# Moving the first row normalisation's statistics from the Vector engine to the Scalar engine, beside the edge sort

A Trainium2 kernel in raw Bass, reviewed for correctness before it was run.

## The reference

~~~python
import numpy as np
import jax
import jax.numpy as jnp
def _softmax(x, axis=-1):
    return jax.nn.softmax(x, axis=axis)
def _gelu(x):
    return jax.nn.gelu(x, approximate=True)
def _silu(x):
    return jax.nn.silu(x)
def _sigmoid(x):
    return jax.nn.sigmoid(x)
def _layernorm(x, axis=-1, eps=1e-05):
    m = jnp.mean(x, axis=axis, keepdims=True)
    v = jnp.var(x, axis=axis, keepdims=True)
    return (x - m) / jnp.sqrt(v + eps)
def _scatter_add(tgt, idx, src, axis=0):
    return tgt.at[idx].add(src)
def _segment_sum(src, seg, n):
    return jax.ops.segment_sum(src, seg, n)
kernel_name = 'mk_gnn_ffn_d2_gnn_r8_ff85ed'
def setup_inputs(seed: int=0):
    np.random.seed(seed)
    _w = jnp.asarray
    def _rec_inputs():
        import jax
        import jax.numpy as jnp
        _gk = jax.random.key(seed)
        x = -0.0003713 + 1 * jax.random.normal(jax.random.fold_in(_gk, 1), (6250, 256), jnp.float32)
        src = jax.random.randint(jax.random.fold_in(_gk, 2), (100000,), 0, 6250, jnp.int32)
        dst = jax.random.randint(jax.random.fold_in(_gk, 3), (100000,), 0, 6250, jnp.int32)
        _o = jnp.argsort(dst, stable=True)
        src = src[_o]
        dst = dst[_o]
        edge_weight = jax.random.uniform(jax.random.fold_in(_gk, 13), (100000,), jnp.float32, 0.0, 0.03125)
        return (x, src, dst, edge_weight)
    x, src, dst, edge_weight = _rec_inputs()
    def _L0_gnn_setup():
        import jax, jax.numpy as jnp
        import numpy as np
        N = 6250
        E = 200000
        D = 256
        H = 256
        EPS = 1e-05
        def _gnn_layer(x, row, col, W, b, g, beta):
            n = x.shape[0]
            neigh = x[col]
            agg = jax.ops.segment_sum(neigh, row, num_segments=n)
            deg = jax.ops.segment_sum(jnp.ones((row.shape[0],), x.dtype), row, num_segments=n)
            deg = jnp.maximum(deg, 1.0)[:, None]
            h = (x + agg / deg) @ W.T + b
            mu = jnp.mean(h, axis=-1, keepdims=True)
            var = jnp.mean(jnp.square(h - mu), axis=-1, keepdims=True)
            hn = (h - mu) * jax.lax.rsqrt(var + EPS) * g + beta
            return jax.nn.silu(hn)
        key = jax.random.key(seed)
        ks = jax.random.split(key, 12)
        x = jax.random.normal(ks[0], (N, D), dtype=jnp.float32)
        edge_index = jax.random.randint(ks[1], (2, E), 0, N, dtype=jnp.int32)
        s0 = 1.0 / np.sqrt(D)
        s1 = 1.0 / np.sqrt(H)
        W0 = jax.random.uniform(ks[2], (H, D), jnp.float32, -s0, s0)
        b0 = jax.random.uniform(ks[3], (H,), jnp.float32, -s0, s0)
        g0 = jnp.ones((H,), jnp.float32)
        beta0 = jnp.zeros((H,), jnp.float32)
        W1 = jax.random.uniform(ks[4], (H, H), jnp.float32, -s1, s1)
        b1 = jax.random.uniform(ks[5], (H,), jnp.float32, -s1, s1)
        g1 = jnp.ones((H,), jnp.float32)
        beta1 = jnp.zeros((H,), jnp.float32)
        return {'x': x, 'edge_index': edge_index, 'W0': W0, 'b0': b0, 'g0': g0, 'beta0': beta0, 'W1': W1, 'b1': b1, 'g1': g1, 'beta1': beta1}
    _L0_gnn_all = _L0_gnn_setup()
    _L0_gnn_in = {k: v for k, v in _L0_gnn_all.items() if k in ('W0', 'b0', 'g0', 'beta0', 'W1', 'b1', 'g1', 'beta1')}
    del _L0_gnn_all
    def _L0_ffn_setup():
        import jax, jax.numpy as jnp
        import numpy as np
        TOP_K = 2
        LN_EPS = 1e-05
        key = jax.random.key(seed)
        ks = jax.random.split(key, 8)
        B, S, D, E, H = (16, 1024, 256, 8, 1024)
        x = jax.random.normal(ks[0], (B, S, D), dtype=jnp.float32)
        Wr = jax.random.normal(ks[1], (D, E), dtype=jnp.float32) * 0.1
        br = jnp.zeros((E,), dtype=jnp.float32)
        ln_g = jnp.ones((E, D), dtype=jnp.float32)
        ln_b = jnp.zeros((E, D), dtype=jnp.float32)
        W1 = jax.random.normal(ks[2], (E, D, H), dtype=jnp.float32) * (1.0 / np.sqrt(D))
        b1 = jnp.zeros((E, H), dtype=jnp.float32)
        W2 = jax.random.normal(ks[3], (E, H, D), dtype=jnp.float32) * (1.0 / np.sqrt(H))
        b2 = jnp.zeros((E, D), dtype=jnp.float32)
        return {'x': x, 'Wr': Wr, 'br': br, 'ln_g': ln_g, 'ln_b': ln_b, 'W1': W1, 'b1': b1, 'W2': W2, 'b2': b2}
    _L0_ffn_all = _L0_ffn_setup()
    _L0_ffn_in = {k: v for k, v in _L0_ffn_all.items() if k in ('Wr', 'br', 'ln_g', 'ln_b', 'W1', 'b1', 'W2', 'b2')}
    del _L0_ffn_all
    def _L1_gnn_setup():
        import jax, jax.numpy as jnp
        import numpy as np
        N_NODES = 12500
        N_EDGES = 400000
        HIDDEN = 256
        key = jax.random.key(seed)
        ks = jax.random.split(key, 6)
        node_states = jax.random.normal(ks[0], (N_NODES, HIDDEN), dtype=jnp.float32)
        edge_src = jax.random.randint(ks[1], (N_EDGES,), 0, N_NODES, dtype=jnp.int32)
        edge_dst = jax.random.randint(ks[2], (N_EDGES,), 0, N_NODES, dtype=jnp.int32)
        edge_weight = jax.random.uniform(ks[3], (N_EDGES,), dtype=jnp.float32) / 32.0
        scale = 1.0 / np.sqrt(HIDDEN)
        W_self = jax.random.normal(ks[4], (HIDDEN, HIDDEN), dtype=jnp.float32) * scale
        W_msg = jax.random.normal(ks[5], (HIDDEN, HIDDEN), dtype=jnp.float32) * scale
        b_self = jnp.zeros((HIDDEN,), dtype=jnp.float32)
        b_msg = jnp.zeros((HIDDEN,), dtype=jnp.float32)
        ln_gamma = jnp.ones((HIDDEN,), dtype=jnp.float32)
        ln_beta = jnp.zeros((HIDDEN,), dtype=jnp.float32)
        return {'node_states': node_states, 'edge_src': edge_src, 'edge_dst': edge_dst, 'edge_weight': edge_weight, 'W_self': W_self, 'b_self': b_self, 'W_msg': W_msg, 'b_msg': b_msg, 'ln_gamma': ln_gamma, 'ln_beta': ln_beta}
    _L1_gnn_all = _L1_gnn_setup()
    _L1_gnn_in = {k: v for k, v in _L1_gnn_all.items() if k in ('W_self', 'b_self', 'W_msg', 'b_msg', 'ln_gamma', 'ln_beta')}
    del _L1_gnn_all
    def _L1_ffn_setup():
        import jax, jax.numpy as jnp
        import numpy as np
        B, S, D = (8, 512, 256)
        H = 4 * D
        CAPACITY = 0.5
        key = jax.random.key(seed)
        ks = jax.random.split(key, 6)
        x = jax.random.normal(ks[0], (B, S, D), dtype=jnp.float32)
        attention_mask = jnp.zeros((B, 1, 1, S), dtype=jnp.float32)
        wr = jax.random.normal(ks[1], (D, 1), dtype=jnp.float32) * 0.02
        br = jnp.zeros((1,), dtype=jnp.float32)
        w1 = jax.random.normal(ks[2], (D, H), dtype=jnp.float32) * 0.02
        b1 = jnp.zeros((H,), dtype=jnp.float32)
        w2 = jax.random.normal(ks[3], (H, D), dtype=jnp.float32) * 0.02
        b2 = jnp.zeros((D,), dtype=jnp.float32)
        return {'x': x, 'attention_mask': attention_mask, 'wr': wr, 'br': br, 'w1': w1, 'b1': b1, 'w2': w2, 'b2': b2}
    _L1_ffn_all = _L1_ffn_setup()
    _L1_ffn_in = {k: v for k, v in _L1_ffn_all.items() if k in ('attention_mask', 'wr', 'br', 'w1', 'b1', 'w2', 'b2')}
    del _L1_ffn_all
    return {'x': x, 'src': src, 'dst': dst, 'edge_weight': edge_weight, 'L0_gnn_W0': _L0_gnn_in['W0'], 'L0_gnn_b0': _L0_gnn_in['b0'], 'L0_gnn_g0': _L0_gnn_in['g0'], 'L0_gnn_beta0': _L0_gnn_in['beta0'], 'L0_gnn_W1': _L0_gnn_in['W1'], 'L0_gnn_b1': _L0_gnn_in['b1'], 'L0_gnn_g1': _L0_gnn_in['g1'], 'L0_gnn_beta1': _L0_gnn_in['beta1'], 'L0_ffn_Wr': _L0_ffn_in['Wr'], 'L0_ffn_br': _L0_ffn_in['br'], 'L0_ffn_ln_g': _L0_ffn_in['ln_g'], 'L0_ffn_ln_b': _L0_ffn_in['ln_b'], 'L0_ffn_W1': _L0_ffn_in['W1'], 'L0_ffn_b1': _L0_ffn_in['b1'], 'L0_ffn_W2': _L0_ffn_in['W2'], 'L0_ffn_b2': _L0_ffn_in['b2'], 'L1_gnn_W_self': _L1_gnn_in['W_self'], 'L1_gnn_b_self': _L1_gnn_in['b_self'], 'L1_gnn_W_msg': _L1_gnn_in['W_msg'], 'L1_gnn_b_msg': _L1_gnn_in['b_msg'], 'L1_gnn_ln_gamma': _L1_gnn_in['ln_gamma'], 'L1_gnn_ln_beta': _L1_gnn_in['ln_beta'], 'L1_ffn_attention_mask': _L1_ffn_in['attention_mask'], 'L1_ffn_wr': _L1_ffn_in['wr'], 'L1_ffn_br': _L1_ffn_in['br'], 'L1_ffn_w1': _L1_ffn_in['w1'], 'L1_ffn_b1': _L1_ffn_in['b1'], 'L1_ffn_w2': _L1_ffn_in['w2'], 'L1_ffn_b2': _L1_ffn_in['b2']}
def reference(x, src, dst, edge_weight, L0_gnn_W0, L0_gnn_b0, L0_gnn_g0, L0_gnn_beta0, L0_gnn_W1, L0_gnn_b1, L0_gnn_g1, L0_gnn_beta1, L0_ffn_Wr, L0_ffn_br, L0_ffn_ln_g, L0_ffn_ln_b, L0_ffn_W1, L0_ffn_b1, L0_ffn_W2, L0_ffn_b2, L1_gnn_W_self, L1_gnn_b_self, L1_gnn_W_msg, L1_gnn_b_msg, L1_gnn_ln_gamma, L1_gnn_ln_beta, L1_ffn_attention_mask, L1_ffn_wr, L1_ffn_br, L1_ffn_w1, L1_ffn_b1, L1_ffn_w2, L1_ffn_b2):
    import jax
    import jax.numpy as jnp
    def _L0_gnn_ref(x, edge_index, W0, b0, g0, beta0, W1, b1, g1, beta1):
        import jax, jax.numpy as jnp
        import numpy as np
        N = 6250
        E = 200000
        D = 256
        H = 256
        EPS = 1e-05
        def _gnn_layer(x, row, col, W, b, g, beta):
            n = x.shape[0]
            neigh = x[col]
            agg = jax.ops.segment_sum(neigh, row, num_segments=n)
            deg = jax.ops.segment_sum(jnp.ones((row.shape[0],), x.dtype), row, num_segments=n)
            deg = jnp.maximum(deg, 1.0)[:, None]
            h = (x + agg / deg) @ W.T + b
            mu = jnp.mean(h, axis=-1, keepdims=True)
            var = jnp.mean(jnp.square(h - mu), axis=-1, keepdims=True)
            hn = (h - mu) * jax.lax.rsqrt(var + EPS) * g + beta
            return jax.nn.silu(hn)
        row, col = (edge_index[0], edge_index[1])
        x = _gnn_layer(x, row, col, W0, b0, g0, beta0)
        x = _gnn_layer(x, row, col, W1, b1, g1, beta1)
        return x
    def _L0_ffn_ref(x, Wr, br, ln_g, ln_b, W1, b1, W2, b2):
        import jax, jax.numpy as jnp
        import numpy as np
        TOP_K = 2
        LN_EPS = 1e-05
        B, S, D = x.shape
        N = B * S
        xt = x.reshape(N, D)
        logits = xt @ Wr + br
        probs = jax.nn.softmax(logits, axis=-1)
        top_p, top_idx = jax.lax.top_k(probs, TOP_K)
        weights = top_p / top_p.sum(axis=-1, keepdims=True)
        mu = xt.mean(axis=-1, keepdims=True)
        var = ((xt - mu) ** 2).mean(axis=-1, keepdims=True)
        xn = (xt - mu) * jax.lax.rsqrt(var + LN_EPS)
        xe = xn[None, :, :] * ln_g[:, None, :] + ln_b[:, None, :]
        h = jax.nn.gelu(jnp.einsum('end,edh->enh', xe, W1) + b1[:, None, :], approximate=False)
        y = jnp.einsum('enh,ehd->end', h, W2) + b2[:, None, :]
        y_tok = jnp.transpose(y, (1, 0, 2))
        sel = jnp.take_along_axis(y_tok, top_idx[:, :, None], axis=1)
        out = (weights[:, :, None] * sel).sum(axis=1)
        return out.reshape(B, S, D)
    def _L1_gnn_ref(node_states, edge_src, edge_dst, edge_weight, W_self, b_self, W_msg, b_msg, ln_gamma, ln_beta):
        import jax, jax.numpy as jnp
        import numpy as np
        N_NODES = 12500
        N_EDGES = 400000
        HIDDEN = 256
        n = node_states.shape[0]
        gathered = edge_weight[:, None] * node_states[edge_src]
        aggregate = jax.ops.segment_sum(gathered, edge_dst, num_segments=n)
        updated = node_states @ W_self.T + b_self + aggregate @ W_msg.T + b_msg
        mean = jnp.mean(updated, axis=-1, keepdims=True)
        var = jnp.var(updated, axis=-1, keepdims=True)
        normed = (updated - mean) * jax.lax.rsqrt(var + 1e-05) * ln_gamma + ln_beta
        return jax.nn.gelu(normed, approximate=False)
    def _L1_ffn_ref(x, attention_mask, wr, br, w1, b1, w2, b2):
        import jax, jax.numpy as jnp
        import numpy as np
        B, S, D = (8, 512, 256)
        H = 4 * D
        CAPACITY = 0.5
        b, s, d = x.shape
        weights = (jnp.einsum('bsd,do->bso', x, wr) + br)[..., 0]
        k = max(1, int(CAPACITY * s))
        kk = k - 1 if k > 1 else 1
        _, idx = jax.lax.top_k(weights, k)
        sel_idx = idx[:, :kk]
        sel = jnp.take_along_axis(x, sel_idx[:, :, None], axis=1)
        h = jax.nn.gelu(jnp.einsum('bkd,dh->bkh', sel, w1) + b1)
        y = jnp.einsum('bkh,hd->bkd', h, w2) + b2
        w_sel = jnp.take_along_axis(weights, sel_idx, axis=1)
        y = y * w_sel[..., None]
        batch_idx = jnp.arange(b)[:, None]
        processed = jnp.zeros_like(x).at[batch_idx, sel_idx].set(y)
        return processed + x
    edge_index = jnp.stack([src, dst])
    x = x + _L0_gnn_ref(_layernorm(x, axis=-1), edge_index, L0_gnn_W0, L0_gnn_b0, L0_gnn_g0, L0_gnn_beta0, L0_gnn_W1, L0_gnn_b1, L0_gnn_g1, L0_gnn_beta1)
    x = x + _L0_ffn_ref(_layernorm(x, axis=-1)[None], L0_ffn_Wr, L0_ffn_br, L0_ffn_ln_g, L0_ffn_ln_b, L0_ffn_W1, L0_ffn_b1, L0_ffn_W2, L0_ffn_b2)[0]
    x = x + _L1_gnn_ref(_layernorm(x, axis=-1), src, dst, edge_weight, L1_gnn_W_self, L1_gnn_b_self, L1_gnn_W_msg, L1_gnn_b_msg, L1_gnn_ln_gamma, L1_gnn_ln_beta)
    x = x + _L1_ffn_ref(_layernorm(x, axis=-1)[None], L1_ffn_attention_mask, L1_ffn_wr, L1_ffn_br, L1_ffn_w1, L1_ffn_b1, L1_ffn_w2, L1_ffn_b2)[0]
    return x
_drawn_inputs = setup_inputs
def setup_inputs(seed=0):
    import zlib
    import numpy as np
    out = dict(_drawn_inputs(seed))
    spreads = {'L0_gnn_g0': (1.0, 0.2),
     'L0_gnn_beta0': (0.0, 0.1),
     'L0_gnn_g1': (1.0, 0.2),
     'L0_gnn_beta1': (0.0, 0.1),
     'L0_ffn_br': (0.0, 0.1),
     'L0_ffn_ln_g': (1.0, 0.2),
     'L0_ffn_ln_b': (0.0, 0.1),
     'L0_ffn_b1': (0.0, 0.1),
     'L0_ffn_b2': (0.0, 0.1),
     'L1_gnn_b_self': (0.0, 0.1),
     'L1_gnn_b_msg': (0.0, 0.1),
     'L1_gnn_ln_gamma': (1.0, 0.2),
     'L1_gnn_ln_beta': (0.0, 0.1),
     'L1_ffn_b1': (0.0, 0.8),
     'L1_ffn_b2': (0.0, 0.8)}
    factors = {'edge_weight': 3.339, 'L1_ffn_wr': 5.769, 'L1_ffn_w1': 7.031, 'L1_ffn_w2': 6.492}
    for name, (base, spread) in spreads.items():
        noise = np.random.default_rng([zlib.crc32(name.encode()), seed]).standard_normal(out[name].shape)
        drawn = base * np.exp(spread * noise) if base else spread * noise
        out[name] = jnp.asarray(drawn.astype(out[name].dtype))
    for name, factor in factors.items():
        out[name] = (out[name] * factor).astype(out[name].dtype)
    return out
~~~

## The kernel before

This version passed the check below.

Parts that the change does not touch are left out, as marked.

~~~python
from contextlib import ExitStack
import numpy as np
import concourse.bass as bass
from concourse import mybir
ALU = mybir.AluOpType
ACT = mybir.ActivationFunctionType
AX = mybir.AxisListType.X
F32 = mybir.dt.float32
BF16 = mybir.dt.bfloat16
F16 = mybir.dt.float16
U16 = mybir.dt.uint16
I32 = mybir.dt.int32
P = 128
N = 6250
D = 256
KB = D // P
H = 1024
HB = H // P
NT = -(-N // P)
LAST = N - (NT - 1) * P
E = 100000
EC = 784
EROWS = E // EC
ETAIL = E - EROWS * EC
PAIR = 2
EU = 4
GROUPS = 7
LAG = 3
SU = GROUPS * EU
HALF, QUARTERS = 4, 4
CH = EC
PLAN = HALF * QUARTERS
SPLIT = 8
GC = CH // SPLIT
LAYERS = SPLIT // 2
SEGS = SPLIT * NT
BIG = CH // PAIR
PIECES = -(-(BIG + SEGS) // PLAN) * PLAN
COLUMNS = PAIR * PIECES
AHEAD = 2 * HALF * PAIR
REACH = GC // PAIR + NT
MID = EC // 2
EVEN = EROWS // 16 * 16
KEYBITS = 13
LOWBITS = 9
LOW = 1 << LOWBITS
EX = 8
TOP = 2
FT = 256
MOE_TILES = (TOP * N + EX * (FT - 1)) // FT
KEEP = N // 2 - 1
MOD_TILES = -(-KEEP // FT)
MOD_COLS = MOD_TILES * FT // P
EPS = 1e-5
ROUNDS, WAYS = 4, 15
U = 7
STEPS = NT // U
TWICE = 64 + NT
BATCH = 7
BATCHES = GC // BATCH
# ... lines 61 to 80 left out
def gate(eng, sem, value, passed):
    eng.wait_ge(sem, value)
    eng.sem_inc(passed, 1)
def rows(dram, t, n=P):
    return dram[t * P:t * P + n, :]
def tiles(dram, a, b):
    return dram[a * P:b * P, :].rearrange("(t p) d -> p t d", p=P)
class Program:
    def __init__(self, nc, ctx):
        self.nc, self.ctx, self.names, self.stage = nc, ctx, 0, ""
    def sb(self, name, shape, dt=F32, ctx=None):
        return (ctx or self.ctx).enter_context(self.nc.sbuf_tensor(self.stage + name, shape, dt))
    def ps(self, name, shape, ctx):
        return ctx.enter_context(self.nc.psum_tensor(self.stage + name, shape, F32))
    def sem(self, name, ctx):
        return self.nc.alloc_semaphore(self.stage + name)
def sort_edges_and_normalize(p, io, dram):
    nc = p.nc
    with ExitStack() as ctx:
        keys = p.sb("keys", [P, 2, EC], I32, ctx)
        key = [keys[:, k, :] for k in range(2)]
        weight = p.edge_weight[:, 0:EC]
        win_i = p.sb("win_i", [P, EC], I32, ctx)
        win = p.sb("win", [P, EC], F16, ctx)
        mask = p.sb("mask", [P, U, EC], F16, ctx)
        ones_row = p.plan[:, 0:GC // 2].bitcast(F16)
        ranks = p.sb("ranks", [P, 4, EC], F32, ctx)
        pos = ranks[:, 0, :]
        pos_i, lane, local = (ranks[:, k, :].bitcast(I32) for k in range(1, 4))
        running, base_i = ranks[:, 1, :], lane
        before = p.sb("before16", [P, P], F16, ctx)
        before_twice = p.plan[0:NT, GC:GC + TWICE].bitcast(F32)
        strip = p.sb("strip", [P, NT - 1 + TWICE], F16, ctx)
        chosen = p.sb("chosen", [TWICE, NT], F16, ctx)
        total = p.sb("total", [P, 2 * SPLIT], F32, ctx)
        full, start = (total[:, k * SPLIT:(k + 1) * SPLIT] for k in range(2))
        room = p.acc[:].rearrange("p t d -> p (t d)")
        used = 0
        def take(width):
            nonlocal used
            used += width
            return room[:, used - width:used]
        zero = take(4 * D)
        wload = take(4 * KB * D).rearrange("p (k b d) -> p k b d", k=4, b=KB)
        xb = p.xb
        norm = RowNorm(p, ctx, p.norm_end)
        spare = p.sb("spare", [P, U + 9], F32, ctx)
        base = take(EC // 2).bitcast(F16)
        hot = lambda ap: ap.rearrange("p (c m) -> p c m", c=BATCH)
        in_ranks = ranks[:].rearrange("p k c -> p (k c)")
        lane_hot = [[hot(take(BATCH * P)) for slot in range(2)],
                    [hot(in_ranks[:, slot * BATCH * P:(slot + 1) * BATCH * P]) for slot in range(2)]]
        col_hot = [[hot(take(BATCH * GC)) for slot in range(2)] for k in range(2)]
        in_mask = mask[:].rearrange("p u c -> p (u c)").bitcast(F32)
        values = [[take(BATCH * GC) for slot in range(2)],
                  [in_mask[:, 0:2 * BATCH * GC], keys[:].bitcast(F32).rearrange("p k c -> p (k c)")[:, 0:2 * BATCH * GC]]]
        edge_lane, edge_col = [p.rec1[:, 0, :], take(EC)], [p.rec1[:, 1, :], take(EC)]
        edge_rec = [p.edge_row[:].bitcast(F32), take(EC)]
        placed = [p.ps(f"placed{k}", [P, 2, 512], ctx) for k in range(2)]
        counted = p.ps("counted", [P, 2, 512], ctx)
        small = p.ps("small", [P, 512], ctx)
        psw = [p.ps("psw", [P, 512], ctx), counted[:, 1, :]]
        s = lambda name: p.sem(name, ctx)
        s_const, s_keys0, s_keys1, s_keyfill = s("s_const"), s("s_keys0"), s("s_keys1"), s("s_keyfill")
        s_dve = s("s_dve")
        s_zero, s_xpad, s_x, s_xnout = s("s_zero"), s("s_xpad"), s("s_x"), s("s_xnout")
        s_wload, s_wT, s_wcopied = s("s_wload"), s("s_wT"), s("s_wcopied")
        s_pool, s_small = s("s_pool"), s("s_small")
        s_lane, s_col, s_placed, s_whole = (
            [s(f"{name}{k}") for k in range(2)] for name in ("s_lane", "s_col", "s_placed", "s_whole"))
        s_value, s_scaled = s("s_value"), s("s_scaled")
        s_seen, s_tools, s_mask, s_counted, s_full, s_excl, s_base, s_again, s_rank, s_pos = (
            s(n) for n in ("s_seen", "s_tools", "s_mask", "s_counted", "s_full", "s_excl", "s_base", "s_again", "s_rank",
                           "s_pos"))
        block = ctx.enter_context(nc.Block())
        weights = [io["L0_gnn_W0"], io["L0_gnn_W1"], io["L1_gnn_W_self"], io["L1_gnn_W_msg"]]
        slots, turns = [t[:, :, 0:MID] for t in (placed[0], placed[1], counted)], (0, 1, 2, 0, 1, 2, 1)
        group_out = [[placed[k][:, h, 0:(k + 1) * GC] for h in range(2)] for k in range(2)]
        PER = 2 * BATCHES
        def columns_at(i, h, b):
            return bass.ds(2 * GC * i + GC * h + BATCH * b, BATCH)
        def wide(ap, width):
            return ap.unsqueeze(2).to_broadcast([P, BATCH, width])
        def scaled(k, slot, n):
            return values[k][slot].rearrange("p (c f m) -> p c f m", c=BATCH, f=k + 1)[:, :, n, :]
        AHEAD = 2
        @block.gpsimd
        def _(pool):
            c = Chain(pool, s_pool)
            c.done(nc.gpsimd.memset(p.ident[:], 0.0))
            c.done(nc.gpsimd.memset(p.before[:], 1.0))
            c.done(nc.gpsimd.memset(p.upto[:], 1.0))
            c.done(nc.gpsimd.iota(p.iota[:], [[1, P]], base=0, channel_multiplier=0,
                                  allow_small_or_imprecise_dtypes=True))
            c.settle()
            nc.gpsimd.affine_select(out=p.ident[:], in_=p.ident[:], compare_op=ALU.not_equal, fill=1.0, base=0,
                                    pattern=[[-1, P]], channel_multiplier=1).then_inc(s_const, 1)
            nc.gpsimd.affine_select(out=p.before[:], in_=p.before[:], compare_op=ALU.is_gt, fill=0.0, base=0,
                                    pattern=[[1, P]], channel_multiplier=-1).then_inc(s_const, 1)
            nc.gpsimd.affine_select(out=p.upto[:], in_=p.upto[:], compare_op=ALU.is_ge, fill=0.0, base=0,
                                    pattern=[[1, P]], channel_multiplier=-1).then_inc(s_const, 1)
            nc.gpsimd.iota(p.chunk_no[:], [[1, PIECES]], base=0, channel_multiplier=0,
                           allow_small_or_imprecise_dtypes=True).then_inc(s_const, 1)
            nc.gpsimd.iota(p.part_no[:], [[0, 1]], base=0, channel_multiplier=1,
                           allow_small_or_imprecise_dtypes=True).then_inc(s_const, 1)
            nc.gpsimd.iota(p.node_no[:], [[P, NT]], base=0, channel_multiplier=1,
                           allow_small_or_imprecise_dtypes=True).then_inc(s_const, 1)
            with pool.Fori(0, LAYERS) as i:
                for h in range(2):
                    for b in range(BATCHES):
                        slot, n, at = b % 2, PER * i + BATCHES * h + b, columns_at(i, h, b)
                        pool.wait_ge(s_col[0], n + 1)
                        nc.gpsimd.tensor_tensor(scaled(0, slot, 0), col_hot[0][slot], wide(edge_rec[0][:, at], GC),
                                                ALU.mult).then_inc(s_value, 1)
        @block.scalar
        def _(act):
            for k in range(4):
                act.dma_start(wload[:, k, :, :], weights[k].rearrange("(b p) d -> p b d", p=P)).then_inc(s_wload, 16)
            for k in range(4):
                for kb in range(KB):
                    n = k * KB + kb
                    act.wait_ge(s_wT, n + 1)
                    nc.scalar.activation(p.wT[:, k, kb, :], psw[n % 2][:, 0:D], ACT.Copy).then_inc(s_wcopied, 1)
            norm.root(act)
            norm.apply_rest(act, xb, xb)
            def whole(i, h):
                at = bass.ds(2 * GC * i + GC * h, GC)
                for k, out in enumerate((p.edge_local[:, at], p.rec1[:, :, at])):
                    act.wait_ge(s_placed[k], 2 + PER * i + BATCHES * (h + 1))
                    source = group_out[k][h].rearrange("p (f c) -> p f c", f=2) if k else group_out[k][h]
                    nc.scalar.activation(out, source, ACT.Copy).then_inc(s_whole[k], 1)
            def weigh(i, h, b):
                slot, n = b % 2, PER * i + BATCHES * h + b
                act.wait_ge(s_col[1], n + 1)
                for j in range(BATCH):
                    at = bass.ds(2 * GC * i + GC * h + BATCH * b + j, 1)
                    for f, value in enumerate((edge_rec[1], weight)):
                        last = nc.scalar.activation(scaled(1, slot, f)[:, j, :], col_hot[1][slot][:, j, :], ACT.Copy,
                                                    scale=value[:, at])
                last.then_inc(s_scaled, 1)
            with act.Fori(0, LAYERS) as i:
                for h in range(2):
                    for b in range(BATCHES):
                        weigh(i, h, b)
                    whole(i, h)
        @block.sync
        def _(sp):
            def load(out, source, sem):
                for a, b in ((0, EVEN), (EVEN, EROWS)):
                    sp.dma_start(out[a:b, :], source[a * EC:b * EC].rearrange("(p c) -> p c", c=EC)).then_inc(sem, 16)
                sp.dma_start(out[EROWS:EROWS + 1, 0:ETAIL],
                             source[EROWS * EC:E].rearrange("(a c) -> a c", a=1)).then_inc(sem, 16)
            sp.wait_ge(s_keyfill, 1)
            load(key[0], io["src"], s_keys0)
            sp.wait_ge(s_keyfill, 2)
            load(key[1], io["dst"], s_keys1)
            sp.wait_ge(s_keyfill, 3)
            load(weight, io["edge_weight"], s_keys1)
            sp.wait_ge(s_xpad, 1)
            sp.dma_start(xb[:, 0:NT - 1, :], tiles(io["x"], 0, NT - 1)).then_inc(s_x, 16)
            sp.dma_start(xb[0:LAST, NT - 1, :], rows(io["x"], NT - 1, LAST)).then_inc(s_x, 16)
            sp.wait_ge(s_zero, 1)
            zeros = 0
            for name in ("moe_in", "moe_out"):
                flat = dram[name].rearrange("(g r) d -> g (r d)", r=4)
                total = flat.shape[0]
                first = 0 if name.endswith("in") else total - P // 4
                for g in range(first, total, P):
                    n = min(P, total - g)
                    sp.dma_start(flat[g:g + n, :], zero[0:n, :]).then_inc(s_zero, 16)
                    zeros += 1
            send_steps(sp, norm.made(), dram["xn"], xb, s_xnout)
            sp.wait_ge(s_xnout, 16 * STEPS)
            small = 0
            with nc.allow_non_contiguous_dma("small parameters"):
                for dst, source in p.small:
                    sp.dma_start(dst, source).then_inc(s_small, 16)
                    small += 1
            sp.wait_ge(s_small, 16 * small)
            sp.wait_ge(s_zero, 1 + 16 * zeros)
        @block.tensor
        def _(pe):
            def place():
                with pe.Fori(0, LAYERS) as i:
                    for h in range(2):
                        for k in range(2):
                            pe.wait_ge(s_whole[k], 2 * i + h + 1)
                        for b in range(BATCHES):
                            slot, n = b % 2, PER * i + BATCHES * h + b
                            for k in range(2):
                                pe.wait_ge(s_lane[k], n + 1)
                                pe.wait_ge(s_scaled if k else s_value, n + 1)
                                rhs = values[k][slot].rearrange("p (c m) -> p c m", c=BATCH)
                                for j in range(BATCH):
                                    mm = nc.tensor.matmul(group_out[k][h], lane_hot[k][slot][:, j, :], rhs[:, j, :],
                                                          start=(b == 0 and j == 0),
                                                          stop=(b == BATCHES - 1 and j == BATCH - 1))
                                mm.then_inc(s_placed[k], 1)
            def count(k):
# ... lines 280 to 321 left out
        def _(dve):
            c = Chain(dve, s_dve)
            M = TWICE
# ... lines 325 to 405 left out
            nc.vector.memset(weight, 0.0).then_inc(s_keyfill, 1)
            nc.vector.memset(xb[:, NT - 1, :], 0.0).then_inc(s_xpad, 1)
            nc.vector.memset(zero, 0.0).then_inc(s_zero, 1)
            c.done(nc.vector.memset(p.ones[:], 1.0))
# ... lines 410 to 412 left out
            c.done(nc.vector.memset(chosen[:], 0.0))
            c.done(nc.vector.memset(before_twice, 0.0))
            c.settle()
            for k in (NT - 1, M - 1):
                c.done(nc.vector.memset(strip[:, k:k + 1], 1.0))
            for k in range(U):
                nc.vector.memset(spare[:, k:k + 1], 0.0).then_inc(s_counted, 1)
            for k in range(2):
                for h in range(2):
                    nc.vector.memset(spare[:, U + 2 * h + k:U + 2 * h + k + 1], 0.0).then_inc(s_placed[k], 1)
                    nc.vector.memset(spare[:, U + 4 + 2 * h + k:U + 4 + 2 * h + k + 1], 0.0).then_inc(s_whole[k], 1)
            nc.vector.memset(spare[:, U + 8:U + 9], 0.0).then_inc(s_pos, 1)
            dve.wait_ge(s_const, 6)
            c.done(nc.vector.tensor_copy(before[:], p.before[:]))
            for a in (0, M - NT):
                c.done(nc.vector.tensor_copy(before_twice[:, a:a + NT], p.before[0:NT, 0:NT]))
            c.done(nc.vector.tensor_copy(chosen[0:NT, :], p.ident[0:NT, 0:NT]))
            c.done(nc.vector.tensor_scalar(chosen[M - NT:M, :], p.ident[M - NT:M, M - NT:M], float(LOW), None, ALU.mult))
            c.settle()
            nc.vector.memset(spare[:, 0:1], 0.0).then_inc(s_tools, 1)
            dve.wait_ge(s_keys0, 48)
            dve.wait_ge(s_keys1, 96)
            for k in range(2):
                records(k)
                count(k)
                rank(k)
                places(k)
            dve.wait_ge(s_x, 32)
            with dve.Fori(0, STEPS) as i:
                for u in range(U):
                    norm.take(flat(xb[:, bass.ds(U * i + u, 1), :]), U * i + u).then_inc(s_dve, 1)
            c.n += NT
            c.settle()
            norm.finish(dve, c)
            norm.apply(dve, xb, xb)
            place()
class RowNorm:
    def __init__(self, p, ctx, room=None):
        self.p = p
        tag = f"n{p.names}"
        p.names += 1
        sizes = {"stats": [P, NT, 6], "mean": [P, NT], "half": [P, NT], "var": [P, NT], "rstd": [P, NT], "shift": [P, NT]}
        self.stats, self.mean, self.half, self.var, self.rstd, self.shift = room.rooms if room else (
            p.sb(tag + name, size, F32, ctx) for name, size in sizes.items())
        self.rooms = (self.stats, self.mean, self.half, self.var, self.rstd, self.shift)
        self.s_var = p.sem(tag + "s_var", ctx)
        self.s_std = p.sem(tag + "s_std", ctx)
        self.s_shift, self.s_by_dve, self.s_by_act = (p.sem(tag + x, ctx) for x in ("s_shift", "s_by_dve", "s_by_act"))
    def take(self, row, t):
        return self.p.nc.vector.bn_stats(self.stats[:, bass.ds(t, 1), :].rearrange("p a s -> p (a s)"), row)
    def finish(self, dve, c, part=0, t=slice(0, NT), shift=False):
        v, st = self.p.nc.vector, self.stats[:, t, :]
        mean, half, var, rstd = (x[:, t] for x in (self.mean, self.half, self.var, self.rstd))
        c.done(v.tensor_tensor(mean, st[:, :, 1], st[:, :, 4], ALU.add))
        c.done(v.tensor_tensor(half, st[:, :, 1], st[:, :, 4], ALU.subtract))
        c.done(v.tensor_tensor(var, st[:, :, 2], st[:, :, 5], ALU.add))
        c.settle()
        c.done(v.tensor_scalar(mean, mean, 0.5, None, ALU.mult))
        c.done(v.tensor_tensor(half, half, half, ALU.mult))
        c.done(v.tensor_scalar(var, var, 4.0 / D, None, ALU.mult))
        c.settle()
        c.link(v.tensor_tensor(var, var, half, ALU.add))
        v.tensor_scalar(var, var, 0.25, None, ALU.mult).then_inc(self.s_var, 1)
        dve.wait_ge(self.s_std, part + 1)
        c.link(v.reciprocal(rstd, rstd))
        if shift:
            v.scalar_tensor_tensor(out=self.shift[:, t], in0=mean, scalar=-1.0, in1=rstd,
                                   op0=ALU.mult, op1=ALU.mult).then_inc(self.s_shift, 1)
    def apply_part(self, act, buf, out, part, t0, t1):
        act.wait_ge(self.s_shift, part + 1)
        for t in range(t0, t1):
            self.p.nc.scalar.activation(out[:, t, :], buf[:, t, 0:D], ACT.Identity, bias=self.shift[:, t:t + 1],
                                        scale=self.rstd[:, t:t + 1]).then_inc(self.s_by_act, 1)
    BY_DVE = 4
    def apply(self, dve, buf, out):
        v = self.p.nc.vector
        v.scalar_tensor_tensor(out=self.shift[:], in0=self.mean[:], scalar=-1.0, in1=self.rstd[:],
                               op0=ALU.mult, op1=ALU.mult).then_inc(self.s_shift, 1)
        with dve.Fori(0, STEPS) as i:
            for u in range(self.BY_DVE):
                t = bass.ds(U * i + u, 1)
                v.tensor_scalar(flat(out[:, t, :]), flat(buf[:, t, 0:D]), self.mean[:, t], self.rstd[:, t],
                                ALU.subtract, ALU.mult).then_inc(self.s_by_dve, 1)
    def apply_rest(self, act, buf, out):
        act.wait_ge(self.s_shift, 1)
        with act.Fori(0, STEPS) as i:
            for u in range(self.BY_DVE, U):
                t = bass.ds(U * i + u, 1)
                self.p.nc.scalar.activation(flat(out[:, t, :]), flat(buf[:, t, 0:D]), ACT.Identity,
                                            bias=self.shift[:, t], scale=self.rstd[:, t]).then_inc(self.s_by_act, 1)
    def made(self):
        return [(self.s_by_dve, self.BY_DVE), (self.s_by_act, U - self.BY_DVE)]
    def root(self, act, part=0, t=slice(0, NT)):
        act.wait_ge(self.s_var, part + 1)
        self.p.nc.scalar.activation(self.rstd[:, t], self.var[:, t], ACT.Sqrt, bias=self.p.eps[:, 0:1]).then_inc(self.s_std, 1)
def flat(ap):
    return ap.rearrange("p a d -> p (a d)")
def send_steps(sp, made, dram, buf, sem):
    with sp.Fori(0, STEPS) as i:
        for counted, per in made:
            sp.wait_ge(counted, per * i + per)
        sp.dma_start(dram[bass.ds(P * U * i, P * U), :].rearrange("(t p) d -> p t d", p=P),
                     buf[:, bass.ds(U * i, U), 0:D]).then_inc(sem, 16)
class Binning:
    def __init__(self, p, ctx, bins, chunks):
# ... lines 518 to 536 left out
    def products(self, pe, k, count, s_count):
# ... lines 538 to 550 left out
        last.then_inc(self.s_row, 1)
    def starts(self, dve, c, k, shift, chunk):
        p, nc, B = self.p, self.p.nc, self.bins
        c.done(nc.vector.memset(self.onesb[:], 1.0))
# ... lines 555 to 582 left out
def sum_over_edges(p, source, order, weighted, fresh, own=None, centre=()):
    nc, v = p.nc, p.nc.vector
    with ExitStack() as ctx:
# ... lines 586 to 617 left out
        if fresh:
            room = p.acc[:].rearrange("p t d -> p (t d)")
            at = 0
            M = TWICE
            def take(width, of=P):
                nonlocal at
                at += width
# ... lines 625 to 659 left out
        STEPE = PIECES // PLAN
# ... lines 661 to 687 left out
        def _(act):
            if fresh:
                for k in range(fields):
                    act.wait_ge(s_turned, k + 1)
                    for n in range(2):
                        nc.scalar.activation(dense_flip[k][:, 512 * n:512 * (n + 1)], banks[2 * k + n][0:GC, :],
                                             ACT.Copy).then_inc(s_kept_flip, 1)
                def clear(a, b):
                    nc.scalar.activation(room[:, a:b], p.eps[:].to_broadcast([P, b - a]), ACT.Copy,
                                         scale=0.0).then_inc(s_zeroed, 1)
                clear(0, early)
                clear(at, NT * (D + 1))
# ... lines 700 to 703 left out
            for n, columns_of in enumerate(centre):
                nc.scalar.activation(columns_of, columns_of, ACT.Copy, accum_out=middle[:, n:n + 1]).then_inc(s_totals, 1)
            if centre:
                act.wait_ge(s_totals, len(centre))
                nc.scalar.activation(middle[:], middle[:], ACT.Copy, scale=-1.0 / D).then_inc(s_middle, 1)
                act.wait_ge(s_middle, 1)
            for n, columns_of in enumerate(centre):
                nc.scalar.activation(columns_of, columns_of, ACT.Identity, bias=middle[:, n:n + 1]).then_inc(s_centred, 1)
            if centre:
                act.wait_ge(s_centred, len(centre))
            def step(t, q):
                rows_of = flat(p.xb[:, bass.ds(t, 1), :])
                nc.scalar.activation(own_row[:, q, :], rows_of, ACT.Copy).then_inc(s_put, 1)
                act.wait_ge(s_flip, t + 1)
                nc.scalar.activation(own_flip[:, q, :], ps_flip[q][:, 0:D], ACT.Copy).then_inc(s_copied, 1)
                gate(act, s_own, t + 1, s_taken)
                nc.scalar.activation(rows_of, ps_own[q][:, 0:D], ACT.Copy).then_inc(s_kept, 1)
            if own is not None:
                over_steps(act, step)
# ... lines 723 to 810 left out
        def _(dve):
# ... lines 812 to 818 left out
            def segments(c):
                L = LAYERS
# ... lines 821 to 922 left out
            TURN = HALF * PAIR
            def build(half, c, built):
                out = onehot[:, half * TURN:(half + 1) * TURN, :]
                if weighted:
                    v.tensor_copy(now[:, half, 0, :], p.edge_local[:, bass.ds(c, TURN)]).then_inc(s_built, 1)
                    v.tensor_copy(now[:, half, 1, :], p.edge_weight[:, bass.ds(c, TURN)]).then_inc(s_built, 1)
                    dve.wait_ge(s_built, 2 * built)
                    for j in range(TURN):
# ... lines 931 to 971 left out
BANK = [0, 1, 2, 0, 1, 2, 3]
class Project:
    def __init__(self, p, ctx, rhs, cols, put, take, then):
        self.p, self.rhs, self.cols, self.put, self.take, self.then = p, rhs, cols, put, take, then
        n = len(rhs)
# ... lines 977 to 991 left out
    PUT, FLIP = 4, 2
    def dve(self, dve, c):
# ... lines 994 to 1002 left out
        def tile(t, u, more):
# ... lines 1004 to 1008 left out
            dve.wait_ge(self.s_out, t + 1)
            self.take(t, self.ps_out[BANK[u]]).then_inc(self.s_taken, 1)
            if more >= self.PUT:
                put(t + self.PUT, (u + self.PUT) % U)
# ... lines 1013 to 1042 left out
    def act(self, act):
        nc, n = self.p.nc, len(self.rhs)
        for k in range(3):
            nc.scalar.activation(self.spare[:, 3 + k:4 + k], self.p.eps[:], ACT.Copy).then_inc(self.s_copied, 1)
        def tile(t, u, more):
            act.wait_ge(self.s_flip, t + 1)
            nc.scalar.activation(self.flip[:, u, :], self.ps_flip[BANK[u]][:, 0:n * D], ACT.Copy).then_inc(self.s_copied, 1)
        self.steps(act, tile)
def last_index(pool, value):
# ... lines 1052 to 1054 left out
BANKS, FLIPS, PUTS = 4, 2, 4
SCALE_LAG, ACTIVE_LAG, SUM_LAG = 9, 10, 12
def gnn_dense(p, wk, mean_of_edges, row_bias, gamma, beta, func, residual, copy, left=None, shift=True):
    nc, v = p.nc, p.nc.vector
    with ExitStack() as ctx:
# ... lines 1060 to 1107 left out
        def _(act):
            def keep(t):
                act.wait_ge(s_flip, t + 1)
                if t >= U:
                    act.wait_ge(s_out, t - U + 1)
                nc.scalar.activation(flip[:, t % U, :], ps_flip[t % BANKS][:, 0:D], ACT.Copy).then_inc(s_copied, 1)
            for t in range(FLIPS):
                keep(t)
            for n in range(NT + ACTIVE_LAG):
                if n + FLIPS < NT:
                    keep(n + FLIPS)
                if n < NT:
                    act.wait_ge(s_out, n + 1)
                    if n >= 2:
                        act.wait_ge(s_square, n - 1)
                    nc.scalar.activation(squares[:, n % 2, :], ps_out[n % BANKS][:, 0:D], ACT.Square, scale=1.0 / 16,
                                         accum_out=std[:, n:n + 1]).then_inc(s_square, 1)
                if at_step(n, ACTIVE_LAG):
                    t = n - ACTIVE_LAG
# ... lines 1127 to 1134 left out
                if n < NT and n % U == U - 1:
                    act.wait_ge(s_square, n + 1)
                    nc.scalar.activation(std[:, group(n // U)], std[:, group(n // U)], ACT.Sqrt,
                                         bias=p.eps[:, 0:1]).then_inc(s_std, 1)
            if residual is not None:
                norm2.root(act)
                if left is None:
                    norm2.apply_rest(act, p.acc, p.xb)
                elif shift:
                    act.wait_ge(norm2.s_shift, 1)
        @block.vector
        def _(dve):
# ... lines 1147 to 1150 left out
            def put(t):
                if t >= U:
                    dve.wait_ge(s_flip, t - U + 1)
                v.scalar_tensor_tensor(out=mixed[:, t % U, :], in0=p.acc[:, t, 0:D], scalar=deg[:, t:t + 1],
                                       in1=p.xb[:, t, :], op0=ALU.mult, op1=ALU.add).then_inc(s_put, 1)
            if mean_of_edges:
                for t in range(PUTS):
                    put(t)
            for n in range(NT + (SCALE_LAG if residual is None else SUM_LAG)):
                if n < NT:
                    dve.wait_ge(s_square, n + 1)
                    v.tensor_tensor(p.acc[:, n, 0:D], ps_out[n % BANKS][:, 0:D], gamma[:], ALU.mult).then_inc(s_taken, 1)
                    if mean_of_edges and n + PUTS < NT:
                        put(n + PUTS)
                if at_step(n, SCALE_LAG):
                    t = n - SCALE_LAG
                    if t % U == 0:
                        dve.wait_ge(s_std, t // U + 1)
                        v.reciprocal(std[:, group(t // U)], std[:, group(t // U)]).then_inc(s_rstd, 1)
                        dve.wait_ge(s_rstd, t // U + 1)
                        dve.wait_ge(s_taken, t + U)
# ... lines 1172 to 1190 left out
        if residual is None:
            @block.sync
            def _(sp):
                send_steps(sp, [(s_active, U)], copy, p.xb, s_copy)
                sp.wait_ge(s_copy, 16 * STEPS)
        else:
            @block.sync
# ... lines 1198 to 1203 left out
def route_to_experts(p):
    nc, v = p.nc, p.nc.vector
    with ExitStack() as outer:
        logits = p.sb("r_logits", [P, NT, EX], F32, outer)
        with ExitStack() as ctx:
# ... lines 1209 to 1219 left out
            def _(pe):
# ... lines 1221 to 1230 left out
                for kb in range(KB):
                    last = nc.tensor.matmul(ps_out[3][:, 0:P], p.ones[:], columns_in[:, kb, :], start=(kb == 0),
                                            stop=(kb == KB - 1))
                last.then_inc(s_total, 1)
                for t in range(NT):
                    if t + 2 < NT:
# ... lines 1237 to 1247 left out
            def _(act):
                norm.root(act, 1)
                for t in range(NT):
                    act.wait_ge(s_flip, t + 1)
                    if t >= U:
                        act.wait_ge(s_out, t - U + 1)
                    nc.scalar.activation(flip[:, t % U, :], ps_flip[t % 4][:, 0:D], ACT.Copy).then_inc(s_copied, 1)
            @block.vector
            def _(dve):
# ... lines 1257 to 1265 left out
                c.link(v.tensor_tensor(norm.var[:], norm.var[:], norm.rstd[:], ALU.mult))
                v.tensor_tensor(norm.var[:], norm.var[:], norm.rstd[:], ALU.mult).then_inc(norm.s_var, 1)
                dve.wait_ge(s_total, 1)
                c.settle()
                v.tensor_tensor(base[:], wide(norm.shift[:]), across(ps_out[3][:, 0:EX]), ALU.mult).then_inc(s_base, 1)
                dve.wait_ge(s_base, 1)
                c.link(v.tensor_tensor(base[:], base[:], across(p.br[:]), ALU.add))
                for t in range(NT):
                    dve.wait_ge(s_out, t + 1)
                    v.scalar_tensor_tensor(out=logits[:, t, :], in0=ps_out[t % 4][:, 0:EX], scalar=scale[:, t:t + 1],
                                           in1=base[:, t, :], op0=ALU.mult, op1=ALU.add).then_inc(s_taken, 1)
                dve.wait_ge(norm.s_std, 2)
                c.link(v.reciprocal(norm.rstd[:], norm.rstd[:]))
                c.link(v.tensor_tensor(norm.rstd[:], norm.rstd[:], scale[:], ALU.mult))
# ... lines 1280 to 1348 left out
def dispatch(p, into, places, choices):
    nc = p.nc
    with ExitStack() as ctx:
# ... lines 1352 to 1361 left out
        def _(pool):
            limit = last_index(pool, places - 1)
            for t in range(NT):
# ... lines 1365 to 1367 left out
                else:
                    pool.wait_ge(norm.s_by_act, (U - norm.BY_DVE) * i + u - norm.BY_DVE + 1)
                for k in range(choices):
                    pool.indirect_dma_start(into[0:places, :], bass.IndirectOffsetOnAxis(ap=p.place_i[:, k, t:t + 1], axis=0),
# ... lines 1372 to 1374 left out
def combine(p, source, choices, share, norm, sent, normed):
    nc, v = p.nc, p.nc.vector
    with ExitStack() as ctx:
# ... lines 1378 to 1401 left out
        def _(sp):
            for i in range(STEPS):
                t = slice(U * i, U * i + U)
                sp.wait_ge(s_used, U * i + U)
                sp.dma_start(tiles(sent, U * i, U * i + U), p.acc[:, t, 0:D]).then_inc(s_sent, 16)
                sp.wait_ge(norm.s_by_act, U * i + U)
                sp.dma_start(tiles(normed, U * i, U * i + U), p.xb[:, t, :]).then_inc(s_sent, 16)
            sp.wait_ge(s_sent, 16 * 2 * STEPS)
        @block.gpsimd
        def _(pool):
# ... lines 1412 to 1423 left out
def ffn(p, source, result, count, weights, experts, func):
    nc, v = p.nc, p.nc.vector
    W1, W2, b1, b2 = weights
    with ExitStack() as ctx:
# ... lines 1428 to 1451 left out
        UPS = HB // 2
# ... lines 1453 to 1463 left out
        def _(sp):
# ... lines 1465 to 1468 left out
            def load_x(t, k):
                sp.dma_start(xin[:, k, :, :], at(x_dram, t)).then_inc(s_x[k], 16)
            def plan(t, n):
                _, values = nc.values_load_multi_w_load_instructions(
# ... lines 1473 to 1522 left out
        def _(pe):
            def flip(t, k, uses):
                pe.wait_ge(s_x[k], 16 * uses + 16)
                for blk in range(2):
                    for kb in range(KB):
# ... lines 1528 to 1572 left out
        def _(act):
            def tile(t, k, uses, left):
                if experts:
                    e = expert(act, t)
                for j in range(HB):
                    bias = flat(b1[:, bass.ds(e, 1), j:j + 1]) if experts else b1[:, j:j + 1]
                    if j % 2 == 0:
                        act.wait_ge(s_up, UPS * t + j // 2 + 1)
                    nc.scalar.activation(hT[:, k, j, :], ps_h[j // 2][:, j % 2, :], func, bias=bias).then_inc(s_act, 1)
            over_tiles(act, tile)
        @block.vector
        def _(dve):
# ... lines 1585 to 1598 left out
            def tile(t, k, uses, left):
# ... lines 1600 to 1606 left out
                for blk in range(2):
                    bias = flat(b2[:, bass.ds(e, 1), :]) if experts else b2[:]
                    v.tensor_tensor(y[:, k, blk, :], ps_y[k][:, blk, :], bias, ALU.add).then_inc(s_y, 1)
            over_tiles(dve, tile)
def modulate_half(p, pair, out, wr, weights):
    nc, v = p.nc, p.nc.vector
    with ExitStack() as outer:
# ... lines 1614 to 1618 left out
        with ExitStack() as ctx:
# ... lines 1620 to 1627 left out
            def _(dve):
                for t in range(NT):
                    dve.wait_ge(norm.s_by_act, t + 1)
                    if t > 0:
                        dve.wait_ge(s_dots, t)
# ... lines 1633 to 1804 left out
        with ExitStack() as ctx:
# ... lines 1806 to 1820 left out
            UPS = HB // 2
# ... lines 1822 to 1909 left out
INS = ["x", "src", "dst", "edge_weight", "L0_gnn_W0", "L0_gnn_b0", "L0_gnn_g0", "L0_gnn_beta0", "L0_gnn_W1",
# ... lines 1911 to 1916 left out
def build(nc, io, out):
    dram = {name: nc.dram_tensor(name, shape, dt).ap() for name, shape, dt in (
# ... lines 1919 to 1979 left out
def kernel(**inputs):
# ... lines 1981 to 1984 left out
    for name in INS:
        a = np.ascontiguousarray(inputs[name])
        arrays[f"in_{name}"] = a
        io[name] = nc.dram_tensor(f"in_{name}", a.shape, mybir.dt.from_np(a.dtype), kind="ExternalInput").ap()
    out = nc.dram_tensor("out", (N, D), F32, kind="ExternalOutput").ap()
# ... lines 1990 to 1993 left out
~~~

## The change

The first layer norm of the node features moves off the Vector engine, which is busy sorting edges. The Scalar engine now sums each row with `accum_out`, scales the sums to minus the mean, accumulates the squared deviations, takes the root and applies the result to all 49 tiles. The Vector engine contributes only a reciprocal and one product, placed between its two sorting passes. The normalised rows can then be sent to `xn` while the second pass is still running.

~~~diff
--- before.py
+++ after.py
@@ -124,8 +124,9 @@
         wload = take(4 * KB * D).rearrange("p (k b d) -> p k b d", k=4, b=KB)
         xb = p.xb
         norm = RowNorm(p, ctx, p.norm_end)
         spare = p.sb("spare", [P, U + 9], F32, ctx)
+        through = p.sb("through", [P, 2, D], F32, ctx)
         base = take(EC // 2).bitcast(F16)
         hot = lambda ap: ap.rearrange("p (c m) -> p c m", c=BATCH)
         in_ranks = ranks[:].rearrange("p k c -> p (k c)")
         lane_hot = [[hot(take(BATCH * P)) for slot in range(2)],
@@ -143,8 +144,9 @@
         s = lambda name: p.sem(name, ctx)
         s_const, s_keys0, s_keys1, s_keyfill = s("s_const"), s("s_keys0"), s("s_keys1"), s("s_keyfill")
         s_dve = s("s_dve")
         s_zero, s_xpad, s_x, s_xnout = s("s_zero"), s("s_xpad"), s("s_x"), s("s_xnout")
+        s_total, s_minus, s_square = s("s_total"), s("s_minus"), s("s_square")
         s_wload, s_wT, s_wcopied = s("s_wload"), s("s_wT"), s("s_wcopied")
         s_pool, s_small = s("s_pool"), s("s_small")
         s_lane, s_col, s_placed, s_whole = (
             [s(f"{name}{k}") for k in range(2)] for name in ("s_lane", "s_col", "s_placed", "s_whole"))
@@ -200,10 +202,26 @@
                 for kb in range(KB):
                     n = k * KB + kb
                     act.wait_ge(s_wT, n + 1)
                     nc.scalar.activation(p.wT[:, k, kb, :], psw[n % 2][:, 0:D], ACT.Copy).then_inc(s_wcopied, 1)
-            norm.root(act)
-            norm.apply_rest(act, xb, xb)
+            act.wait_ge(s_x, 32)
+            for t in range(NT):
+                if t >= 2:
+                    act.wait_ge(s_total, t - 1)
+                nc.scalar.activation(through[:, t % 2, :], xb[:, t, :], ACT.Copy,
+                                     accum_out=norm.mean[:, t:t + 1]).then_inc(s_total, 1)
+            act.wait_ge(s_total, NT)
+            nc.scalar.activation(norm.mean[:], norm.mean[:], ACT.Copy, scale=-1.0 / D).then_inc(s_minus, 1)
+            act.wait_ge(s_minus, 1)
+            for t in range(NT):
+                if t >= 2:
+                    act.wait_ge(s_square, t - 1)
+                nc.scalar.activation(through[:, t % 2, :], xb[:, t, :], ACT.Square, bias=norm.mean[:, t:t + 1],
+                                     accum_out=norm.var[:, t:t + 1]).then_inc(s_square, 1)
+            act.wait_ge(s_square, NT)
+            nc.scalar.activation(norm.rstd[:], norm.var[:], ACT.Sqrt, bias=p.eps[:, 0:1],
+                                 scale=1.0 / D).then_inc(norm.s_std, 1)
+            norm.apply_part(act, xb, xb, 0, 0, NT)
             def whole(i, h):
                 at = bass.ds(2 * GC * i + GC * h, GC)
                 for k, out in enumerate((p.edge_local[:, at], p.rec1[:, :, at])):
                     act.wait_ge(s_placed[k], 2 + PER * i + BATCHES * (h + 1))
@@ -248,9 +266,9 @@
                 for g in range(first, total, P):
                     n = min(P, total - g)
                     sp.dma_start(flat[g:g + n, :], zero[0:n, :]).then_inc(s_zero, 16)
                     zeros += 1
-            send_steps(sp, norm.made(), dram["xn"], xb, s_xnout)
+            send_steps(sp, [(norm.s_by_act, U)], dram["xn"], xb, s_xnout)
             sp.wait_ge(s_xnout, 16 * STEPS)
             small = 0
             with nc.allow_non_contiguous_dma("small parameters"):
                 for dst, source in p.small:
@@ -436,16 +454,12 @@
                 records(k)
                 count(k)
                 rank(k)
                 places(k)
-            dve.wait_ge(s_x, 32)
-            with dve.Fori(0, STEPS) as i:
-                for u in range(U):
-                    norm.take(flat(xb[:, bass.ds(U * i + u, 1), :]), U * i + u).then_inc(s_dve, 1)
-            c.n += NT
-            c.settle()
-            norm.finish(dve, c)
-            norm.apply(dve, xb, xb)
+                if k == 0:
+                    dve.wait_ge(norm.s_std, 1)
+                    c.link(nc.vector.reciprocal(norm.rstd[:], norm.rstd[:]))
+                    nc.vector.tensor_tensor(norm.shift[:], norm.mean[:], norm.rstd[:], ALU.mult).then_inc(norm.s_shift, 1)
             place()
 class RowNorm:
     def __init__(self, p, ctx, room=None):
         self.p = p
~~~

## The check

The check is the build for the chip, then a run in the instruction-level simulator with its race detector on. The run must end, and the outputs must be finite and agree with the reference within bounds. The ways it can end:

A. it passes
B. a data race: two accesses to the same memory (SBUF, PSUM or DRAM) that nothing orders, a PSUM bank conflict among them
C. a semaphore race: a wait that different increments can meet, or an increment or clear that is not ordered with a wait and can change what the wait sees
D. deadlock or hang: instructions wait on each other for ever, whether the build finds the cycle, the simulator stops, or the run times out
E. NaN or inf turns up in an output or on the way
F. wrong values: finite, but they differ from the reference by more than the check allows
G. a read of memory that was never written or still holds another tile's data, or an access out of bounds
H. the build refuses the kernel: no space, an operand or instruction that the hardware rules do not allow, or a check of the builder such as low-precision accumulation
I. the chip stops the program with an error

## The review, before the run

**Least trusted: `p.eps` on the Scalar engine.** The new root reads `bias=p.eps[:, 0:1]` after `act.wait_ge(s_square, NT)`, a semaphore that the Scalar engine itself raises. Previously `norm.root` waited on `s_var`, raised by the Vector engine long after its setup, and that wait also ordered the constant.

Someone in this first block must write `p.eps`. The Pool, Scalar and Sync blocks are visible and do not, and `p.small` is loaded after `xn`. That leaves the Vector setup, most plausibly the three hidden lines after `memset(p.ones[:], 1.0)`.

The Scalar engine's waits before the root are `s_wT`, `s_x` and its own three semaphores:
- `s_x` reaches back to the Vector engine only through `s_keyfill` and `s_xpad`. Both are raised before `p.ones` is written, so they do not cover a later memset.
- `s_wT` comes from weight transposes, which need `p.ident` from Pool and `wload` by DMA.
- No Scalar wait on `s_tools` exists.

If the memset is where it seems to be, its write and the root's read are unordered. The large time gap does not help against a race detector.

**Second doubt: the join before `place()`.** The old code ran `c.settle()` after the statistics, and so after `places(1)`. Now `places(1)` is followed directly by `place()`, which reads `edge_lane[1]` and `edge_col[1]`. If `places` ends in bare `c.done` calls, this is a same-engine read after write with no semaphore. The Trainium skill's VectorE page says the pipeline drain does not make that safe. The new `c.link` at `k == 0` settles only the first pass.

**Checked and found sound**
- `xb` load: the pad memset raises `s_xpad`, Sync waits for it, two DMAs raise `s_x` to 32, and the Scalar engine waits for 32.
- `through`: trip t waits for t-1 completions, so trip t-2 is done before its slot is rewritten. The second loop starts after `s_total` reaches 49.
- `norm.mean`: 49 columns are written, then scaled in place after `s_total` 49. `s_minus` orders it before its use as bias.
- `norm.var` and `norm.rstd`: `s_square` 49 precedes the root. `s_std` 1 precedes the reciprocal, `c.link` settles it, and `s_shift` 1 releases `apply_part`.
- Sending: `apply_part` raises `s_by_act` once per tile in order, 49 in all. `send_steps` waits for 7i+7, at most 49. `s_by_dve` has no waiter left here.
- In-place `xb`: all statistics reads are complete before `apply_part`, and each DMA step waits for its seven tiles.
- Numerics: minus the mean as bias, squares summed, `scale=1.0 / D` plus eps under the root, shift = (-mean)·rstd. This is the reference's two-pass form. Padding rows give 1/sqrt(eps) times zero, which is finite.

**Deadlock.** The Vector engine now waits for `s_std` after `places(0)`. The Scalar engine gets there after eight `s_wT` waits and `s_x`. A cycle would need the Tensor engine to transpose weights only after `count(1)`. Since `psw[1]` borrows `counted[:, 1, :]`, transposing before the counts is the natural order, but those lines are hidden.

**Space.** `through` adds 2 KiB per partition. The visible sort buffers come to about 35 KiB beside two 50 KiB arrays, so this probably fits. Three more semaphores are also probably within the limit.

**PSUM.** No bank gets a new reader or writer.

Chances: A 29%, B 55%, C 3%, D 5%, E 1%, F 2%, G 1%, H 4%, I 0%.

Forecast: B

## The result

The version failed with a data race.

~~~text
RaceCondition: Single-core race (core 0)
READ(eps) without proper synchronization with prior op WRITE(eps) which is DVE instruction #7, but this READ is only synchronized with DVE instructions through #4.
Prior Instruction I-5100 : DVE Memset out=[dt.float32@eps_set:[[1, 128], [1, 1]]] mode=Const constant=925353388  update:S[sort_s_dve]++1
Current Instruction I-573 : ACT Activation wait:S[sort_s_square]>=49 out=[dt.float32@n2rstd_set:[[49, 128], [1, 49]]] in=[dt.float32@n2var_set:[[49, 128], [1, 49]], dt.float32@eps_set:[[1, 128], [1, 1]], 0.00390625, 0] func=ActivationFunctionType.Sqrt  update:S[sort_n3s_std]++1
~~~

## The repair

A later version passed the same check. Against the failing version:

~~~diff
--- before.py
+++ after.py
@@ -212,18 +212,19 @@
             act.wait_ge(s_total, NT)
             nc.scalar.activation(norm.mean[:], norm.mean[:], ACT.Copy, scale=-1.0 / D).then_inc(s_minus, 1)
             act.wait_ge(s_minus, 1)
             for t in range(NT):
                 if t >= 2:
                     act.wait_ge(s_square, t - 1)
                 nc.scalar.activation(through[:, t % 2, :], xb[:, t, :], ACT.Square, bias=norm.mean[:, t:t + 1],
                                      accum_out=norm.var[:, t:t + 1]).then_inc(s_square, 1)
             act.wait_ge(s_square, NT)
+            act.wait_ge(s_tools, 1)
             nc.scalar.activation(norm.rstd[:], norm.var[:], ACT.Sqrt, bias=p.eps[:, 0:1],
                                  scale=1.0 / D).then_inc(norm.s_std, 1)
             norm.apply_part(act, xb, xb, 0, 0, NT)
             def whole(i, h):
                 at = bass.ds(2 * GC * i + GC * h, GC)
                 for k, out in enumerate((p.edge_local[:, at], p.rec1[:, :, at])):
                     act.wait_ge(s_placed[k], 2 + PER * i + BATCHES * (h + 1))
                     source = group_out[k][h].rearrange("p (f c) -> p f c", f=2) if k else group_out[k][h]
                     nc.scalar.activation(out, source, ACT.Copy).then_inc(s_whole[k], 1)
~~~

## Why

**The fault.** The Scalar engine's new root reads a constant that the Vector engine writes, and no wait orders the two:

`nc.scalar.activation(norm.rstd[:], norm.var[:], ACT.Sqrt, bias=p.eps[:, 0:1],`

The only wait on that instruction is `act.wait_ge(s_square, NT)`. The Scalar engine raises `s_square` itself in its own loop, so that wait orders the squares before the root and nothing on any other engine.

The writer named by the tool is a Vector memset of `eps` with constant 925353388, which is 0x3727C5AC, the float32 pattern of 1e-5. It raises only `sort_s_dve`, the Vector engine's own chain semaphore (`s_dve`). No visible wait of the Scalar engine is on it.

**Why the message says "through #4".** The Scalar engine's path back to the Vector engine runs through `act.wait_ge(s_x, 32)`:

- Sync raises `s_x` by the two `xb` loads. Before them it waits for `s_keyfill` 1, 2 and 3 and then for `s_xpad` 1.
- Counting from 1, the three instructions that raise `s_keyfill`, of which only the memset of `weight` is shown, would be Vector instructions #1 to #3. The memset of `xb[:, NT - 1, :]`, which raises `s_xpad`, is #4.
- The memset of `zero` is then #5 and that of `p.ones` is #6. The `eps` memset as #7 comes next, in the part left out.

This count fits both numbers in the message. The eight `s_wT` waits add nothing later, as the tool's #4 confirms.

**What the old code had.** `norm.root` began with `act.wait_ge(self.s_var, part + 1)`. The Vector engine raised `s_var` in `finish`, after its setup and both sorting passes. That wait was there for the variance, and it also ordered `eps`. When the variance moved to the Scalar engine, the wait went away and took the second ordering with it.

**The repair.** Its single added line is `act.wait_ge(s_tools, 1)`, just before the root. The Vector engine raises `s_tools` with `nc.vector.memset(spare[:, 0:1], 0.0).then_inc(s_tools, 1)`. That stands after the constant memsets and after two `c.settle()` calls, which, as their use shows, wait for the chain's outstanding instructions. Reaching `s_tools` 1 therefore implies that the `eps` memset has completed.

This is a real ordering, so it cures the race and does not merely silence the check. It adds no cycle: before `s_tools` the Vector engine's visible waits are for `s_const` and its own chain, and neither depends on the root.

The diff holds no other line, so everything else in the change was sound enough to pass. That includes `places(1)` followed directly by `place()`, the wait on `s_std` between the passes, the `through` buffer and the numerics.

**What is not settled.** The `eps` memset and the body of `Chain` are in parts left out. That the memset is #7 is the tool's statement; its place next to `p.ones` is inferred from the count.

## On a chip

The access is unordered on a chip too, and the Trainium skill's architecture overview calls unsynchronised access by independent engines to the same memory a real hazard. By the code, harm is unlikely. The `eps` memset is three Vector instructions after the one that releases the `xb` load, while the root comes after that load and 99 Scalar activations; a late memset would put a wrong bias under the root, and no chip run is shown.

## The review in hindsight

The review was right in letter and in place. The deciding step was to ask what the Scalar engine's remaining waits reach on the Vector engine: "`s_x` reaches back to the Vector engine only through `s_keyfill` and `s_xpad`". That is the tool's "through #4". It also saw that no Scalar wait on `s_tools` existed, and that wait became the repair.

The second doubt, that dropping `c.settle()` before `place()` leaves a read after write on the Vector engine, did not hold. The repaired version keeps `places(1)` directly before `place()` and passed. The end of `places` is left out above, so the doubt could not be closed by reading. The concerns about a cycle through `count(1)` and about space were likewise answered by the pass.

## What to carry to other kernels

When a computation moves from one engine to another, list every operand of the moved instruction, constants such as an epsilon bias included, and find the wait that orders each one's writer. A removed cross-engine wait may have ordered more than the value it was written for. A wait on a semaphore that no other engine or DMA raises does not by itself order another engine's write before the waiting instruction. A large gap in time orders nothing and does not satisfy the race detector; check for a wait that the writer's completion leads to.
